# A change to a kernel

A Trainium2 kernel in raw Bass. Each change is traced through the code before it is run; then its result is given, and at the end why.

## The inputs

The reference program's inputs, by name, type and shape:

~~~text
x: float32 [16, 112, 256]
ctx_1024: float32 [16, 375, 256]
mask_Bx1xSxS2_if1: int32 [16, 1, 112, 375]
L0_attn_Wq: float32 [256, 256]
L0_attn_bq: float32 [256]
L0_attn_Wk: float32 [256, 256]
L0_attn_bk: float32 [256]
L0_attn_Wv: float32 [256, 256]
L0_attn_bv: float32 [256]
L0_attn_Wo: float32 [256, 256]
L0_xattn_Wq: float32 [256, 256]
L0_xattn_bq: float32 [256]
L0_xattn_Wk: float32 [256, 256]
L0_xattn_bk: float32 [256]
L0_xattn_Wv: float32 [256, 256]
L0_xattn_bv: float32 [256]
L0_xattn_Wo: float32 [256, 256]
L0_xattn_bo: float32 [256]
L0_ffn_gate_w: float32 [1024, 256]
L0_ffn_up_w: float32 [1024, 256]
L0_ffn_down_w: float32 [256, 1024]
L0_ffn_s_in: float32 [1]
L0_ffn_s_in_down: float32 [1]
~~~

## The kernel

This version passes the check below. Parts that the changes do not touch are left out, as marked.

~~~python
from contextlib import ExitStack
import concourse.bass as bass
from concourse import mybir
FP32, BF16, I32 = mybir.dt.float32, mybir.dt.bfloat16, mybir.dt.int32
RMAX = bass.bass_isa.ReduceOp.max
ALU, ACT, AX = mybir.AluOpType, mybir.ActivationFunctionType, mybir.AxisListType
# ... lines 7 to 13 stand in the diff
NE = D // P
HM = H // NE
# ... lines 16 to 19 left out
PEN = -(2.0 ** 100)
EPS = 1e-5
HALF = TOK // 2
SCALE = DH ** -0.5
# ... lines 24 to 30 left out
    def value(self):
        return self.n
# ... lines 33 to 40 left out
def wait(eng, sem, value):
    if isinstance(value, int) and value <= 0:
        return
    eng.wait_ge(sem, value)
def decoder_layer(nc, x, ctx_in, mask, a_wq, a_bq, a_wk, a_bk, a_wv, a_bv, a_wo,
                  c_wq, c_bq, c_wk, c_bk, c_wv, c_bv, c_wo, c_bo,
                  w_gate, w_up, w_down, s_in, s_in_down, out):
    with ExitStack() as stack:
        attention = ExitStack()
        def sb(name, shape, dt=FP32):
            return attention.enter_context(nc.sbuf_tensor(name, shape, dt))
        def keep(name, shape, dt=FP32):
            return stack.enter_context(nc.sbuf_tensor(name, shape, dt))
        def sem(name):
            return stack.enter_context(nc.semaphore(name))
        xsx = keep("xsx", [TOK, B, D + 2])
        xs, mv = xsx[:, :, 0:D], xsx[:, :, D:D + 2]
        identb = keep("identb", [P, P], BF16)
# ... lines 59 to 63 left out
        all_stats = sb("all_stats", [TOK, B, 6])
# ... lines 65 to 85 stand in the diff
        def pa(name, shape, dt=FP32):
            return one.enter_context(nc.psum_tensor("a_" + name, shape, dt))
        raw = sa("raw", [P, 4, NE, D])
        wqT, wkT, wvT, woT = (sa(n, [P, NE, D]) for n in ("wqT", "wkT", "wvT", "woT"))
# ... lines 90 to 96 stand in the diff
        qz, kT = sa("qz", [P, 3, 4, TOK]), sa("kT", [P, 3, NE, TOK])
        v, both = sa("v", [TOK, 4, NPAIR, 3, DH]), sa("both", [TOK, 3, DH])
        ex = sa("ex", [TOK, 4, 4, TOK])
        rden, oT = sa("rden", [P, NE, TOK]), sa("oT", [P, NE, TOK])
        wmax, gmax, glob, g6w, rgw = (sa(n, [P, 3]) for n in ("wmax", "gmax", "glob", "g6w", "rgw"))
        WC = FF
        WBK = WC // BLK
# ... lines 104 to 107 left out
        s_ps = pa("s_ps", [P, 4, 512])
# ... lines 109 to 120 left out
        LAG, WFIRST, WN = 2, 6, 6
# ... lines 122 to 130 left out
        with nc.Block() as block:
            @block.sync
            def _(sp):
# ... lines 134 to 157 left out
                sp.wait_ge(ld_c, 16 * 8)
            @block.gpsimd
            def _(pool):
# ... lines 161 to 168 stand in the diff
                made = 2
                def chain(ins):
                    nonlocal made
                    made += 1
                    ins.then_inc(s["made"], 1)
                    pool.wait_ge(s["made"], made)
# ... lines 175 to 181 left out
                pool.sem_inc(s["rows"], 1)
# ... lines 183 to 201 left out
                for col, q in ((0, TOK - 1), (1, 0)):
                    cells = mpad[:].rearrange("p g (j r) -> p (g j) r", r=32)[:, :, col:col + 1]
                    chain(pool.affine_select(out=cells, in_=cells, compare_op=ALU.not_equal, fill=NEG_SELF, base=-q,
                                             pattern=[[0, 16], [0, 1]], channel_multiplier=1))
                pool.sem_inc(s["aux"], 1)
                for g in range(1, 4):
                    pool.wait_ge(s["stats"], g + 1)
                    part = slice(g * XG, (g + 1) * XG)
# ... lines 210 to 221 stand in the diff
                        pool.wait_ge(s["xn"], t + 1)
# ... lines 223 to 353 left out
                def normal(b):
                    act.wait_ge(s["shift"], b // XG + 1)
                    wait(act, s["xnT_ps"], b - 1)
                    act.activation(xn[:, b % 2], xs[:, b, :], ACT.Identity, bias=mv[:, b, 0:1],
                                   scale=rstd[:, b, 0:1]).then_inc(s["xn"], 1)
# ... lines 359 to 494 left out
                def value(b):
                    for c in range(NE):
                        last = pe.matmul(v_ps, xnT[:, b % 2, c], wvT[:, c, :], start=(c == 0), stop=(c == NE - 1))
                    last.then_inc(s["v_ps"], 1)
# ... lines 499 to 544 left out
        NPT = NT // 2
        HC = 2 * FF
# ... lines 547 to 564 stand in the diff
        g6, rg = sb("g6", [P, 2]), sb("rg", [P, 2])
        g6_x = sb("g6_x", [P, XBK])
        rg_x = sb("rg_x", [P, XBK])
        x_unit, x_t = sb("x_unit", [P, 2 * D]), sb("x_t", [P, 2 * D])
        x_mag, x_r = sb("x_mag", [P, 2 * D], BF16), sb("x_r", [P, 2 * D], BF16)
        x_amax, x_sc, x_su, x_dq, x_inv = (sb("x_" + n, [P, XBK]) for n in ("amax", "sc", "su", "dq", "inv"))
        x_sm, x_sc8 = sb("x_sm", [P, XBK], BF16), sb("x_sc8", [P, XBK], BF16)
        qx = sb("qx", [P, NT, D], BF16)
        gateT, upT = sb("gateT", [P, NE, FF], BF16), sb("upT", [P, NE, FF], BF16)
        downT = sb("downT", [P, FF // P, D], BF16)
        unit = sb("unit", [P, 2, HC])
# ... lines 576 to 579 left out
        silu = sb("silu", [P, 2, FF])
        xT = sb("xT", [P, 2, NE, P], BF16)
        hT = sb("hT", [P, 2, FF // P, P], BF16)
# ... lines 583 to 598 stand in the diff
        def pair_values(rows, r, kc, h):
            return v[0:rows, r, kc, h // 2, h % 2:h % 2 + 2, :].rearrange("p s d -> p (s d)")
# ... lines 601 to 614 left out
        def pair_begun(n):
            return next((p for p in range(NPT - 1) if last_batch(p) + 2 == n), None)
# ... lines 617 to 633 stand in the diff
        stored = [sem(f"stored{r}") for r in range(2)]
# ... lines 635 to 650 stand in the diff
                for p in range(NPT):
                    sp.wait_ge(s["out"], p + 1)
                    sp.dma_start(rows[:, 2 * p:2 * p + 2, :], ores[:, p % 2]).then_inc(stored[p % 2], 16)
                for r in range(2):
                    sp.wait_ge(stored[r], 16 * ((NPT + 1 - r) // 2))
            @block.vector
            def _(dve):
# ... lines 658 to 660 left out
                dve.tensor_scalar(g6[:], gs[:], 1.0 / FP4_MAX, None, ALU.mult)
                link(dve.tensor_scalar(rg[:], gs[:], 1.0 + 2.0 ** -22, None, ALU.mult))
# ... lines 663 to 681 stand in the diff
                    wait(dve, s["pv"], 3 * b - 3)
                    for kc in range(NKC):
# ... lines 684 to 686 left out
                    last.then_inc(s["wide_read"], 1)
# ... lines 688 to 695 stand in the diff
                    wait(dve, s["y_ps"], b + 1)
                    wait(dve, s["biased"], b + 1)
                    dve.tensor_tensor(xs[:, b, :], small[0:TOK, 0:D], xs[:, b, :], ALU.add).then_inc(s["x2"], 1)
                def x_statistics(p):
                    dve.wait_ge(x_in[p], 16 * sum(tile // 2 == p for _, _, tile, _, _ in pieces()))
# ... lines 701 to 703 left out
                def x_variance(p):
                    for t in (2 * p, 2 * p + 1):
                        last = dve.bn_aggr(x_mv[:, t, :], x_stat[:, t, :])
                    link(last)
                    dve.tensor_scalar(x_varp[:, 2 * p:2 * p + 2], x_mv[:, 2 * p:2 * p + 2, 1], EPS, None, ALU.add
                                      ).then_inc(s["x_var"], 1)
                def x_shift(p):
                    dve.wait_ge(s["x_rstd"], p + 1)
                    dve.scalar_tensor_tensor(out=x_shift_t[:, 2 * p:2 * p + 2], in0=x_mv[:, 2 * p:2 * p + 2, 0], scalar=-1.0,
                                             in1=x_rstd[:, 2 * p:2 * p + 2], op0=ALU.mult, op1=ALU.mult
                                             ).then_inc(s["x_shift"], 1)
                def x_block_max(p):
                    dve.wait_ge(s["x_norm"], 2 * p + 2)
                    dve.tensor_reduce(x_amax[:], blocks(x_unit[:]), AX.X, ALU.max,
                                      apply_absolute_value=True).then_inc(s["x_amax"], 1)
                def x_inverse(p):
                    dve.wait_ge(s["x_dq"], p + 1)
                    wait(dve, s["x_t"], p)
                    dve.reciprocal(x_inv[:], x_dq[:]).then_inc(s["x_inv"], 1)
                def x_shifted(p):
                    dve.wait_ge(s["x_mag"], p + 1)
                    dve.scalar_tensor_tensor(out=x_t[:], in0=x_mag[:], scalar=FP4_SHIFT, in1=x_t[:],
                                             op0=ALU.max, op1=ALU.add).then_inc(s["x_sum"], 1)
# ... lines 727 to 731 left out
                    dve.tensor_scalar(x_r[:], x_r[:], FP4_MAX, -FP4_MAX, ALU.min, ALU.max).then_inc(s["x_r"], 1)
                def scales(p):
# ... lines 734 to 744 left out
                    dve.reciprocal(inv[:], b_dq).then_inc(s["inv"], 1)
                def hidden(p, a):
                    n = 2 * p + a + 1
                    dve.wait_ge(s["silu"], n)
# ... lines 749 to 755 stand in the diff
                    for a in range(2):
                        c = slice(a * FF, (a + 1) * FF)
# ... lines 758 to 765 left out
                def output(p):
                    dve.wait_ge(s["d_ps"], p + 1)
                    wait(dve, stored[p % 2], 16 * (p // 2))
                    dve.scalar_tensor_tensor(out=ores[:, p % 2], in0=y_ps, scalar=alpha[:, 2:3],
# ... lines 770 to 821 stand in the diff
                    if k < NPT:
                        hidden(k, 0)
# ... lines 824 to 834 stand in the diff
                    if k == 4:
                        x_inverse(NPT - 1)
# ... lines 837 to 843 left out
# ... lines 844 to 855 stand in the diff
                    act.activation(xn[:, b % 2], xs[:, b, :], ACT.Identity, bias=mv[:, b, 0:1],
                                   scale=rstd[:, b, 0:1]).then_inc(s["xn"], 1)
                def input_copy(q):
                    b, r, _ = q
# ... lines 860 to 862 left out
                def context_copy(q):
                    b, r, _ = q
                    wait(act, s["ctxT_ps"], b + 1)
                    wait(act, s["v_ps"], b - 1)
                    act.copy(ctxT[:, r], wide[:, :, 0:KEYS]).then_inc(s["wide_read"], 1)
# ... lines 868 to 895 stand in the diff
                    for a in range(2):
                        t = 2 * p + a
                        act.activation(x_unit[:, a * D:(a + 1) * D], xt[:, t, :], ACT.Identity,
                                       bias=x_shift_t[:, t:t + 1], scale=x_rstd[:, t:t + 1]).then_inc(s["x_norm"], 1)
                def x_magnitude(p):
                    act.wait_ge(s["x_t"], p + 1)
                    wait(act, s["x_r"], p)
                    act.activation(x_mag[:], x_t[:], ACT.Abs, scale=FP4_SHIFT).then_inc(s["x_mag"], 1)
                def input_T_copy(p):
                    act.wait_ge(s["xT_ps"], p + 1)
                    wait(act, s["up_ps"], 2 * p)
                    act.copy(xT[:], xT_ps).then_inc(s["xT"], 1)
                def gated(p, a):
# ... lines 909 to 915 stand in the diff
                    act.wait_ge(s["t"], 2 * p + a + 1)
                    act.activation(mag[:, c], unit_t[:, c], ACT.Abs, scale=FP4_SHIFT).then_inc(s["mag"], 1)
                def hidden_T_copy(p, a):
                    act.wait_ge(s["hT_ps"], 2 * p + a + 1)
                    wait(act, s["d_ps"], p)
                    act.copy(hT[:, a], hT_ps).then_inc(s["hT"], 1)
# ... lines 922 to 961 stand in the diff
# ... lines 962 to 968 left out
                    if k - 1 < NPT:
                        magnitude(k - 1, 0)
# ... lines 971 to 976 stand in the diff
                        x_magnitude(NPT - 1)
            @block.gpsimd
            def _(pool):
# ... lines 980 to 996 stand in the diff
                    pool.tensor_tensor(xs[:, b, :], xs[:, b, :], cbo[:], ALU.add).then_inc(s["biased"], 1)
                def x_deviation(p):
                    pool.wait_ge(s["x_var"], p + 1)
                    c = slice(2 * p, 2 * p + 2)
                    pool.tensor_tensor(x_rstd[:, c], x_varp[:, c], x_half[:, c], ALU.pow).then_inc(s["x_rstd"], 1)
# ... lines 1002 to 1011 left out
                    pool.tensor_tensor(x_dq[:], x_dq[:], rg_x[:], ALU.mult).then_inc(s["x_dq"], 1)
                def x_units(p):
                    pool.wait_ge(s["x_inv"], p + 1)
                    wait(pool, s["x_r"], p)
                    pool.tensor_tensor(blocks(x_t[:]), blocks(x_unit[:]), spread(x_inv[:], XBK), ALU.mult).then_inc(s["x_t"], 1)
# ... lines 1017 to 1029 left out
                def product(p):
                    pool.wait_ge(s["clipped"], p + 1)
                    wait(pool, s["hT_ps"], 2 * p - 2)
                    for a in range(2):
                        c, bs = slice(a * FF, (a + 1) * FF), slice(a * HBK // 2, (a + 1) * HBK // 2)
                        pool.tensor_tensor(blocks(qv[:, p % 2, c]), blocks(r16[:, c]), spread(sc8[:, p % 2, bs], HBK // 2),
                                           ALU.mult).then_inc(s["qh"], 1)
                pool.wait_ge(s["consts"], 1)
                for n in range(-1, B):
                    new, now, old = in_turn(n + 1), in_turn(n), in_turn(n - 1)
# ... lines 1040 to 1071 stand in the diff
                        x_units(NPT - 1)
# ... lines 1073 to 1075 left out
            def _(pe):
                acts, projects, wide_uses = Count(), Count(), Count()
                def small_free():
                    wait(pe, s["small_read"], acts.value())
                    wait(pe, s["x2"], projects.value())
# ... lines 1081 to 1109 stand in the diff
                        wait(pe, s["prob"], 3 * b + kc + 1)
# ... lines 1111 to 1122 stand in the diff
                    b, r, _ = q
# ... lines 1124 to 1130 left out
                def query(q):
                    small_free()
                    acts.n += 1
                    for m in range(NE):
                        for c in range(NE):
                            last = pe.matmul(small[:, m * TOK:(m + 1) * TOK], cq[:, c, m * P:(m + 1) * P],
# ... lines 1137 to 1144 stand in the diff
                            src = q_w[:, n, j * D + half * P:j * D + (half + 1) * P]
# ... lines 1146 to 1152 stand in the diff
                    wait(pe, in_ctx[r], 16 * half + 16)
# ... lines 1154 to 1159 left out
                def key(q, m):
                    if m == 0:
                        wide_free()
# ... lines 1163 to 1170 stand in the diff
                    for c in range(NE):
                        last = pe.matmul(wide[0:KP, kc // 2, (kc % 2) * D:(kc % 2 + 1) * D],
# ... lines 1173 to 1194 left out
                def gate(p, a):
                    n = 2 * p + a
                    if a == 0:
# ... lines 1198 to 1204 stand in the diff
                            last = pe.matmul(gate_ps[:, h, :], xT[:, a, c, :], gateT[:, c, h * 512:(h + 1) * 512],
                                             start=(c == 0), stop=(c == NE - 1))
                    last.then_inc(s["gate_ps"], 1)
# ... lines 1208 to 1234 left out
                        last.then_inc(s["d_ps"], 1)
# ... lines 1236 to 1287 stand in the diff
                head_outputs(final, 1, 1)
# ... lines 1289 to 1332 left out
~~~

## The check

Each version is built for the chip and then run in the instruction-level simulator with its race detector on. The run must end, and the outputs must be finite and agree with the reference within bounds. A version can fail by a data race, a semaphore race, a deadlock, NaN or inf, wrong values, a read of memory that it has not written, or a refusal by the build. The simulator fills memory that was never written with NaN and refuses most reads of bytes that still belong to an earlier tile. The race detector takes semaphore waits and drains, with what follows from them, as order. Queue order serves between TensorE's matmuls and transposes, except in the row-tile case below; on another engine it does not order a compute instruction's write after an earlier compute instruction's read, whatever the distance. It also counts as data races, when nothing orders them, two engines on one PSUM bank and 32-partition quadrant, reads included; two matmuls from different row tiles of one tiling mode into one bank and quadrant; and two Pool instructions in which different Q7 cores both read or both write the same 16 partitions, the cores being counted from each operand's start partition. A wait on an engine's compute instruction covers its earlier compute instructions. Most reads of SBUF or PSUM bytes last written under another tensor's name are refused, padding included.

## Change 1, to the kernel above

~~~diff
--- before.py
+++ after.py
@@ -7,7 +7,6 @@
 B, TOK, D = 16, 112, 256
 H, DH = 16, 16
 KEYS = 375
-GROUP = 4
 NKC, KP = 3, 125
 FF = 1024
 P = 128
@@ -65,21 +64,20 @@
         stats = all_stats[:, 0:2]
         rstd = sb("rstd", [TOK, B, 1])
         identf = sb("identf", [P, P])
-        own4 = sb("own4", [P, GROUP])
+        own2 = sb("own2", [P, 2])
         cq, ck, cv, cwo = (sb(n, [P, NE, D]) for n in ("cq", "ck", "cv", "cwo"))
         cbq, cbk = (sb(n, [P, NE]) for n in ("cbq", "cbk"))
         cbv, cbo = sb("cbv", [KP, D]), sb("cbo", [TOK, D])
         ctx_sb = sb("ctx_sb", [KP, 2, NKC, D])
-        mask_sb = sb("mask_sb", [P, 2, 2, KEYS], I32)
+        mask_sb = sb("mask_sb", [P, 2, KEYS], I32)
         def two_heads(ap):
             return ap.rearrange("p (n s d) -> p n s d", s=2, d=DH)
         in_ctx, in_mask = [sem(f"in_ctx{r}") for r in range(2)], [sem(f"in_mask{r}") for r in range(2)]
         def load_context(sp, b, r):
             sp.dma_start(ctx_sb[:, r], ctx_in[b].rearrange("(p c) e -> p c e", c=NKC)).then_inc(in_ctx[r], 16)
         def load_mask(sp, b, r):
-            halves = mask[b, 0].rearrange("(u t) k -> t u k", u=2)
             for n in range(2):
-                sp.dma_start(mask_sb[64 * n:64 * n + HALF, r], halves).then_inc(in_mask[r], 16)
+                sp.dma_start(mask_sb[64 * n:64 * n + HALF, r], mask[b, 0, n * HALF:(n + 1) * HALF]).then_inc(in_mask[r], 16)
         one = ExitStack()
         def sa(name, shape, dt=FP32):
             return one.enter_context(nc.sbuf_tensor("a_" + name, shape, dt))
@@ -90,7 +88,7 @@
         raw_w = sa("raw_w", [P, 3, 2 * FF])
         abq, abk, abv = (sa(n, [P, NE]) for n in ("bq", "bk", "bv"))
         bv_cols, bv_row = sa("bv_cols", [P, NE, TOK]), sa("bv_row", [TOK, D])
-        own2, bq_own = sa("own2", [P, 2]), sa("bq_own", [P, 2, NE])
+        bq_own = sa("bq_own", [P, 2, NE])
         aux, corner = sa("aux", [P, TOK], BF16), sa("corner", [P, 4, TOK], BF16)
         mpad, mT = sa("mpad", [TOK, 4, P], BF16), sa("mT", [P, 4, TOK], BF16)
         xn, xnT = sa("xn", [TOK, 2, D]), sa("xnT", [P, 2, NE, TOK])
@@ -161,8 +159,7 @@
                 pool.memset(identf[:], 0.0).then_inc(s["link_p"], 1)
                 pool.memset(identb[:], 0.0).then_inc(s["link_p"], 1)
                 pool.memset(own2[:], SCALE).then_inc(s["link_p"], 1)
-                pool.memset(own4[:], SCALE).then_inc(s["link_p"], 1)
-                pool.wait_ge(s["link_p"], 4)
+                pool.wait_ge(s["link_p"], 3)
                 for m in (identf, identb):
                     pool.affine_select(out=m[:], in_=m[:], compare_op=ALU.not_equal, fill=1.0, base=0,
                                        pattern=[[-1, P]], channel_multiplier=1).then_inc(s["made"], 1)
@@ -210,12 +207,6 @@
                     pool.tensor_tensor(rstd[:, part, 0], varp[:, part], minus_half[:, part], ALU.pow
                                        ).then_inc(s["rstd"], 1)
                     pool.wait_ge(s["rstd"], g + 1)
-                for n in range(2):
-                    rows = own4[n * 64:(n + 1) * 64]
-                    chain(pool.affine_select(out=rows, in_=rows, compare_op=ALU.is_ge, fill=0.0, base=0,
-                                             pattern=[[-DH, GROUP]], channel_multiplier=1))
-                    chain(pool.affine_select(out=rows, in_=rows, compare_op=ALU.is_ge, fill=0.0, base=DH - 1,
-                                             pattern=[[DH, GROUP]], channel_multiplier=-1))
                 pool.wait_ge(s["bv_row"], 1)
                 for t in range(B + LAG + 1):
                     if t < B:
@@ -547,18 +538,18 @@
         HBK, XBK = HC // BLK, 2 * D // BLK
         xn = sb("xn", [TOK, 2, D])
         xnT = sb("xnT", [P, 2, NE, TOK])
-        qz4 = sb("qz4", [P, 2, NE, GROUP, TOK])
+        qz = sb("qz", [P, 2, NE, 2, TOK])
         qT = sb("qT", [P, 2, NE, TOK])
         kT = sb("kT", [P, 2, NE, KEYS])
         v = sb("v", [P, 2, NKC, NPAIR, 3, DH])
         work = sb("work", [P, NKC * NPAIR * TOK * 2])
         ex2 = work[:].rearrange("p (k n t s) -> p k n t s", k=NKC, n=NPAIR, s=2)
         oT = sb("oT", [P, 2, NE, TOK])
-        negmax = sb("negmax", [P, 2, HALF], BF16)
+        negmax = sb("negmax", [P, TOK], BF16)
         den = sb("den", [P, NKC, TOK])
         rden = sb("rden", [P, NKC, TOK])
         ctxT = sb("ctxT", [P, 2, NE, KEYS])
-        pen = sb("pen", [P, 2, 2, NKC, KP], BF16)
+        pen = sb("pen", [P, 2, NKC, KP], BF16)
         xt = sb("xt", [P, NT, D])
         x_stat, x_mv = sb("x_stat", [P, NT, 6]), sb("x_mv", [P, NT, 2])
         x_varp, x_rstd, x_shift_t, x_half = (sb(n, [P, NT]) for n in ("x_varp", "x_rstd", "x_sh", "x_half"))
@@ -583,16 +574,20 @@
         ores = sb("ores", [P, 2, 2, D])
         inv = sb("b_inv", [P, HBK])
         sm, sc8 = sb("b_sm", [P, HBK], BF16), sb("b_sc8", [P, 2, HBK], BF16)
-        scores = [attention.enter_context(nc.psum_tensor(f"scores{i}", [P, 2, 512], FP32)) for i in range(2)]
+        scores = attention.enter_context(nc.psum_tensor("scores", [P, 4, 512], FP32))
         head_out = attention.enter_context(nc.psum_tensor("head_out", [P, 512], FP32))
         small = attention.enter_context(nc.psum_tensor("small", [P, 512], FP32))
         wide = attention.enter_context(nc.psum_tensor("wide", [P, 2, 512], FP32))
-        gate_ps, up_ps = scores
+        gate_ps, up_ps = scores[:, 0:2], scores[:, 2:4]
         xT_ps = wide[:, 0].bitcast(BF16)[:, 0:2 * D].rearrange("p (a c t) -> p a c t", a=2, c=NE)
         hT_ps = wide[:, 1].bitcast(BF16).rearrange("p (c t) -> p c t", c=FF // P)
-        wT_ps = small[:].bitcast(BF16)
         y_ps = small[:].rearrange("p (a d) -> p a d", a=2)
         b_amax, b_sc, b_su, b_dq = (head_out[:, n * HBK:(n + 1) * HBK] for n in range(4))
+        def wT_ps(i):
+            return scores[:, i % 4].bitcast(BF16)
+        def weight_half(i):
+            dst = (gateT, upT, downT)[i // 2][:].rearrange("p a b -> p (a b)")
+            return dst[:, i % 2 * FF:(i % 2 + 1) * FF]
         def pair_output(h):
             c, j = h // 2 // 4, h // 2 % 4
             return head_out[32 * j:32 * j + 32, c * TOK:(c + 1) * TOK]
@@ -617,17 +612,13 @@
         def in_turn(b):
             return (b, b % 2, b // 2) if 0 <= b < B else None
         WT = 6
-        def weight_pieces(b):
-            return max(0, min(b - 1, WT))
-        def query_reads(b):
-            return 2 * b + 2 + weight_pieces(b)
         def values_read(b):
             return 3 * b + 3
         s = {n: sem("c_" + n) for n in (
             "xn", "biased", "pen", "xnT_ps", "small_read", "q_ps", "qz",
             "ctxT_ps", "wide_read", "k_ps", "v_ps", "s_ps", "max", "sm_ps", "exp", "rden", "prob",
             "pv", "oT", "y_ps", "x2", "wT_ps", "link_d", "link_p",
-            "consts", "x_var", "x_rstd", "x_shift", "x_norm", "x_amax", "x_dq", "x_inv", "x_t", "x_mag", "x_sum", "x_r", "x_q",
+            "w_act", "w_dve", "consts", "x_var", "x_rstd", "x_shift", "x_norm", "x_amax", "x_dq", "x_inv", "x_t", "x_mag", "x_sum", "x_r", "x_q",
             "xT_ps", "xT", "gate_ps", "up_ps", "silu", "hidden", "inv", "t", "mag", "clipped", "qh",
             "hT_ps", "hT", "d_ps", "out")}
         x_in = [sem(f"x_in{p}") for p in range(NPT)]
@@ -635,16 +626,16 @@
         with nc.Block() as block:
             @block.sync
             def _(sp):
-                for n in range(B + 1):
+                for n in range(B + 2):
                     if n + 1 >= 2 and n + 1 < B:
                         wait(sp, s["ctxT_ps"], n)
                         load_context(sp, n + 1, (n + 1) % 2)
                         wait(sp, s["pen"], n)
                         load_mask(sp, n + 1, (n + 1) % 2)
-                    if n >= 1:
-                        sp.wait_ge(s["x2"], n)
+                    if n >= 2:
+                        sp.wait_ge(s["x2"], n - 1)
                         for b, row, tile, off, rows in pieces():
-                            if b == n - 1:
+                            if b == n - 2:
                                 sp.dma_start(xt[off:off + rows, tile, :], xs[row:row + rows, b, :]
                                              ).then_inc(x_in[tile // 2], 16)
                 rows = out.rearrange("b t d -> (b t) d").rearrange("(n p) d -> p n d", p=P)
@@ -663,19 +654,24 @@
                 link(dve.reciprocal(rg[:], rg[:]))
                 dve.tensor_scalar(g6_x[:], g6[:, 0:1].to_broadcast([P, XBK]), 1.0, None, ALU.mult)
                 dve.tensor_scalar(rg_x[:], rg[:, 0:1].to_broadcast([P, XBK]), 1.0, None, ALU.mult).then_inc(s["consts"], 1)
-                def unit_max(q, kc, u):
-                    b, r, _ = q
-                    wait(dve, s["s_ps"], 6 * b + 2 * kc + u + 1)
-                    dve.tensor_reduce(negmax[0:KP, u, :],
-                                      scores[u][0:KP, :, 0:HM * HALF].rearrange("p a (h t) -> p t a h", h=HM),
+                def weight_piece(i):
+                    dve.wait_ge(s["wT_ps"], i + 1)
+                    dve.tensor_copy(weight_half(i), wT_ps(i)).then_inc(s["w_dve"], 1)
+                def key_max(q, kc):
+                    b, r, _ = q
+                    wait(dve, s["s_ps"], 3 * b + kc + 1)
+                    dve.tensor_reduce(negmax[0:KP, :],
+                                      scores[0:KP, :, 0:4 * TOK].rearrange("p j (h t) -> p t j h", h=4),
                                       AX.XY, ALU.max, negate=True).then_inc(s["max"], 1)
                 def head_sum(q, kc, u):
                     b, r, _ = q
                     half = slice(u * HALF, (u + 1) * HALF)
-                    wait(dve, s["exp"], 6 * b + 2 * kc + u + 1)
+                    wait(dve, s["exp"], 6 * b + 2 * kc + 2)
                     link(dve.tensor_reduce(den[0:KP, kc, half], ex2[0:KP, kc, :, half, :].rearrange("p g t s -> p t g s"),
                                            AX.XY, ALU.add))
-                    dve.reciprocal(rden[0:KP, kc, half], den[0:KP, kc, half]).then_inc(s["rden"], 1)
+                def inverse(q, kc):
+                    b, r, _ = q
+                    dve.reciprocal(rden[0:KP, kc, :], den[0:KP, kc, :]).then_inc(s["rden"], 1)
                 def values(q):
                     b, r, _ = q
                     wait(dve, s["v_ps"], b + 1)
@@ -688,8 +684,8 @@
                 def penalty(q):
                     b, r, half = q
                     wait(dve, in_mask[r], 32 * half + 32)
-                    wait(dve, s["s_ps"], 6 * b - 6)
-                    dve.tensor_scalar(pen[:, r], mask_sb[:, r].rearrange("t u (p c) -> t u c p", c=NKC), 0, PEN,
+                    wait(dve, s["s_ps"], 3 * b - 3)
+                    dve.tensor_scalar(pen[:, r], mask_sb[:, r].rearrange("t (p c) -> t c p", c=NKC), 0, PEN,
                                       ALU.is_equal, ALU.mult).then_inc(s["pen"], 1)
                 def residual(q):
                     b, r, _ = q
@@ -749,7 +745,7 @@
                     dve.wait_ge(s["up_ps"], n)
                     wait(dve, s["t"], 2 * p - 2)
                     dve.scalar_tensor_tensor(
-                        out=unit[:, p % 2, a * FF:(a + 1) * FF].rearrange("p (c f) -> p c f", c=2), in0=up_ps[:],
+                        out=unit[:, p % 2, a * FF:(a + 1) * FF].rearrange("p (c f) -> p c f", c=2), in0=up_ps,
                         scalar=alpha[:, 1:2], in1=silu[:, a].rearrange("p (c f) -> p c f", c=2),
                         op0=ALU.mult, op1=ALU.mult).then_inc(s["hidden"], 1)
                 def rounded(p):
@@ -770,52 +766,56 @@
                                              in1=xt[:, 2 * p:2 * p + 2, :], op0=ALU.mult, op1=ALU.add
                                              ).then_inc(s["out"], 1)
                 for n in range(-1, B):
-                    new, now, old = in_turn(n + 1), in_turn(n), in_turn(n - 1)
+                    new, now, old, older = (in_turn(n + i) for i in (1, 0, -1, -2))
                     first, second, third = pair_begun(n), pair_begun(n - 1), pair_begun(n - 2)
+                    if old:
+                        head_sum(old, 2, 0)
                     if now:
-                        unit_max(now, 0, 0)
+                        key_max(now, 0)
                     if old:
                         head_sum(old, 2, 1)
-                    if third is not None:
-                        x_shifted(third)
+                        inverse(old, 2)
+                    if older:
+                        residual(older)
+                    if second is not None:
+                        x_shift(second)
                     if now:
-                        unit_max(now, 0, 1)
+                        values(now)
+                        key_max(now, 1)
                         head_sum(now, 0, 0)
-                        values(now)
+                        head_sum(now, 0, 1)
+                        inverse(now, 0)
                     if first is not None:
                         x_statistics(first)
                     if second is not None:
                         x_block_max(second)
+                    if third is not None:
+                        x_shifted(third)
                     if now:
-                        unit_max(now, 1, 0)
-                        head_sum(now, 0, 1)
+                        head_sum(now, 1, 0)
+                        key_max(now, 2)
+                        head_sum(now, 1, 1)
+                        inverse(now, 1)
                     if new:
                         penalty(new)
+                    if first is not None:
+                        x_variance(first)
                     if second is not None:
                         x_inverse(second)
-                    if now:
-                        unit_max(now, 1, 1)
-                        head_sum(now, 1, 0)
                     if third is not None:
                         x_rounded(third)
-                    if now:
-                        unit_max(now, 2, 0)
-                        head_sum(now, 1, 1)
-                    if first is not None:
-                        x_variance(first)
-                    if now:
-                        unit_max(now, 2, 1)
-                        head_sum(now, 2, 0)
-                    if old:
-                        residual(old)
-                    if first is not None:
-                        x_shift(first)
+                    if n < 0:
+                        for i in range(1, WT, 2):
+                            weight_piece(i)
                 final = in_turn(B - 1)
+                head_sum(final, 2, 0)
                 head_sum(final, 2, 1)
-                x_block_max(NPT - 2)
+                inverse(final, 2)
+                residual(in_turn(B - 2))
+                x_shift(NPT - 2)
                 hidden(0, 0)
                 hidden(0, 1)
-                x_inverse(NPT - 2)
+                x_block_max(NPT - 2)
                 residual(final)
                 for k in range(1, NPT + 1):
                     scales(k - 1)
@@ -824,11 +824,12 @@
                     if k >= 3:
                         output(k - 3)
                     if k == 1:
-                        x_shifted(NPT - 2)
-                        x_rounded(NPT - 2)
+                        x_inverse(NPT - 2)
                         x_statistics(NPT - 1)
                         x_variance(NPT - 1)
                     if k == 2:
+                        x_shifted(NPT - 2)
+                        x_rounded(NPT - 2)
                         x_shift(NPT - 1)
                     if k == 3:
                         x_block_max(NPT - 1)
@@ -844,12 +845,12 @@
                 output(NPT - 1)
             @block.scalar
             def _(act):
-                def unit_exp(q, kc, u):
-                    b, r, _ = q
-                    wait(act, s["sm_ps"], 6 * b + 2 * kc + u + 1)
+                def half_exp(q, kc, i):
+                    b, r, _ = q
+                    wait(act, s["sm_ps"], 6 * b + 2 * kc + i + 1)
                     wait(act, s["pv"], 3 * b + kc - 2)
-                    act.activation(ex2[0:KP, kc, :, u * HALF:(u + 1) * HALF, :].rearrange("p (a g) t s -> p a g s t", a=2),
-                                   scores[u][0:KP, :, 0:HM * HALF].rearrange("p a (g s t) -> p a g s t", s=2, t=HALF),
+                    act.activation(ex2[0:KP, kc, 4 * i:4 * i + 4].rearrange("p (j m) t s -> p j m s t", m=NE),
+                                   scores[0:KP, 2 * i:2 * i + 2, 0:4 * TOK].rearrange("p j (m s t) -> p j m s t", m=NE, s=2),
                                    ACT.Exp).then_inc(s["exp"], 1)
                 def normal(b):
                     wait(act, s["xnT_ps"], b - 1)
@@ -868,28 +869,26 @@
                 def queries(q):
                     b, r, _ = q
                     wait(act, s["q_ps"], b + 1)
-                    wait(act, s["qz"], 2 * b - 2)
+                    wait(act, s["qz"], b - 1)
                     for m in range(NE):
                         last = act.activation(qT[:, r, m], small[:, m * TOK:(m + 1) * TOK],
                                               ACT.Identity, bias=cbq[:, m:m + 1])
                     last.then_inc(s["small_read"], 1)
                 def weight_piece(i):
-                    dst = (gateT, upT, downT)[i // 2][:].rearrange("p a b -> p (a b)")
                     act.wait_ge(s["wT_ps"], i + 1)
-                    act.copy(dst[:, i % 2 * FF:(i % 2 + 1) * FF], wT_ps).then_inc(s["small_read"], 1)
+                    act.copy(weight_half(i), wT_ps(i)).then_inc(s["w_act"], 1)
                 def output_copy(q):
                     b, r, _ = q
                     wait(act, s["pv"], 3 * b + 3)
                     wait(act, s["y_ps"], b - 1)
                     act.copy(oT[:, r].rearrange("p g t -> p (g t)"), head_out[:, 0:NE * TOK]).then_inc(s["oT"], 1)
-                def keys(q):
-                    b, r, _ = q
-                    wait(act, s["k_ps"], b + 1)
-                    wait(act, s["s_ps"], 6 * b - 6)
-                    for m in range(NE):
-                        last = act.activation(kT[:, r, m], wide[:, m, 0:KEYS], ACT.Identity,
-                                              bias=cbk[:, m:m + 1])
-                    last.then_inc(s["wide_read"], 1)
+                def keys(q, m):
+                    b, r, _ = q
+                    wait(act, s["k_ps"], 2 * b + m + 1)
+                    wait(act, s["s_ps"], 3 * b - 3)
+                    last = act.activation(kT[:, r, m], wide[:, m, 0:KEYS], ACT.Identity, bias=cbk[:, m:m + 1])
+                    if m == NE - 1:
+                        last.then_inc(s["wide_read"], 1)
                 def x_normal(p):
                     act.wait_ge(s["x_shift"], p + 1)
                     wait(act, s["x_t"], p)
@@ -909,7 +908,7 @@
                     n = 2 * p + a
                     act.wait_ge(s["gate_ps"], n + 1)
                     wait(act, s["hidden"], n - 1)
-                    act.activation(silu[:, a].rearrange("p (c f) -> p c f", c=2), gate_ps[:], ACT.Silu,
+                    act.activation(silu[:, a].rearrange("p (c f) -> p c f", c=2), gate_ps, ACT.Silu,
                                    scale=alpha[:, 0:1]).then_inc(s["silu"], 1)
                 def magnitude(p, a):
                     c = slice(a * FF, (a + 1) * FF)
@@ -922,40 +921,40 @@
                 normal(0)
                 for n in range(-1, B):
                     new, now, old = in_turn(n + 1), in_turn(n), in_turn(n - 1)
-                    first, second = pair_begun(n), pair_begun(n - 1)
+                    second, third = pair_begun(n - 1), pair_begun(n - 2)
                     if now:
-                        unit_exp(now, 0, 0)
+                        half_exp(now, 0, 0)
+                        half_exp(now, 0, 1)
                     if new:
                         input_copy(new)
+                        context_copy(new)
+                    if third is not None:
+                        x_magnitude(third)
+                    if second is not None:
+                        x_normal(second)
                     if now:
-                        unit_exp(now, 0, 1)
+                        half_exp(now, 1, 0)
+                        half_exp(now, 1, 1)
                     if new:
-                        context_copy(new)
                         queries(new)
-                    if now:
-                        unit_exp(now, 1, 0)
-                        unit_exp(now, 1, 1)
+                        keys(new, 0)
                     if old:
                         output_copy(old)
-                    if new and 1 <= n + 1 <= WT:
-                        weight_piece(n)
+                    if new:
+                        keys(new, 1)
+                    if n < 0:
+                        for i in range(0, WT, 2):
+                            weight_piece(i)
                     if now:
-                        unit_exp(now, 2, 0)
-                    if new:
-                        keys(new)
-                        if n + 2 < B:
-                            normal(n + 2)
-                    if second is not None:
-                        x_magnitude(second)
-                    if now:
-                        unit_exp(now, 2, 1)
-                    if first is not None:
-                        x_normal(first)
+                        half_exp(now, 2, 0)
+                        half_exp(now, 2, 1)
+                    if n + 2 < B:
+                        normal(n + 2)
                 input_T_copy(0)
                 gated(0, 0)
                 gated(0, 1)
                 output_copy(in_turn(B - 1))
-                x_magnitude(NPT - 2)
+                x_normal(NPT - 2)
                 input_T_copy(1)
                 for k in range(1, NPT + 2):
                     if k < NPT:
@@ -971,6 +970,8 @@
                         magnitude(k - 1, 1)
                     if 1 <= k < NPT - 1:
                         input_T_copy(k + 1)
+                    if k == 1:
+                        x_magnitude(NPT - 2)
                     if k == 2:
                         x_normal(NPT - 1)
                     if k == 4:
@@ -980,17 +981,16 @@
                 link = Links(pool, s["link_p"])
                 def normalise(q, kc):
                     b, r, _ = q
-                    wait(pool, s["rden"], 6 * b + 2 * kc + 2)
+                    wait(pool, s["rden"], 3 * b + kc + 1)
                     over = rden[0:KP, kc, :].unsqueeze(1).unsqueeze(3).to_broadcast([KP, NPAIR, TOK, 2])
                     pool.tensor_tensor(ex2[0:KP, kc], ex2[0:KP, kc], over, ALU.mult).then_inc(s["prob"], 1)
                 def own_queries(q):
                     b, r, _ = q
-                    wait(pool, s["s_ps"], 6 * b - 6)
-                    wait(pool, s["small_read"], query_reads(b))
-                    for m in range(NE):
-                        pool.tensor_tensor(qz4[:, r, m], qT[:, r, m].unsqueeze(1).to_broadcast([P, GROUP, TOK]),
-                                           own4[:].unsqueeze(2).to_broadcast([P, GROUP, TOK]),
-                                           ALU.mult).then_inc(s["qz"], 1)
+                    wait(pool, s["s_ps"], 3 * b - 3)
+                    wait(pool, s["small_read"], 2 * b + 2)
+                    pool.tensor_tensor(qz[:, r], qT[:, r].unsqueeze(2).to_broadcast([P, NE, 2, TOK]),
+                                       own2[:].unsqueeze(1).unsqueeze(3).to_broadcast([P, NE, 2, TOK]),
+                                       ALU.mult).then_inc(s["qz"], 1)
                 def output_bias(q):
                     b, r, _ = q
                     pool.wait_ge(s["xn"], b + 1)
@@ -1040,32 +1040,33 @@
                     first, second, third = pair_begun(n), pair_begun(n - 1), pair_begun(n - 2)
                     if old:
                         normalise(old, 2)
+                    if now:
+                        normalise(now, 0)
                     if second is not None:
                         x_scales(second)
-                    if now:
-                        normalise(now, 0)
                     if new:
                         own_queries(new)
                         output_bias(new)
+                    if now:
+                        normalise(now, 1)
                     if second is not None:
                         x_units(second)
                     if third is not None:
                         x_product(third)
                     if first is not None:
                         x_deviation(first)
-                    if now:
-                        normalise(now, 1)
                 normalise(in_turn(B - 1), 2)
                 x_scales(NPT - 2)
-                x_units(NPT - 2)
                 for k in range(1, NPT + 2):
                     if k >= 2:
                         product(k - 2)
                     if k - 1 < NPT:
                         units(k - 1)
                     if k == 1:
+                        x_units(NPT - 2)
+                        x_deviation(NPT - 1)
+                    if k == 2:
                         x_product(NPT - 2)
-                        x_deviation(NPT - 1)
                     if k == 3:
                         x_scales(NPT - 1)
                     if k == 4:
@@ -1081,29 +1082,33 @@
                 def wide_free():
                     wait(pe, s["wide_read"], wide_uses.value())
                     wide_uses.n += 1
-                def score(q, kc, u):
-                    b, r, _ = q
-                    wait(pe, s["exp"], 6 * b + 2 * kc + u - 1)
-                    for n in range(2):
-                        pe.matmul(scores[u][0:KP, n, 0:HM * HALF], pen[64 * n:64 * n + HALF, r, u, kc, :],
-                                  identb[64 * n:64 * n + HALF, 64 * n:64 * n + HALF].unsqueeze(1).to_broadcast([HALF, HM, HALF]),
-                                  start=True, stop=False, skip_group_check=True)
+                def score(q, kc):
+                    b, r, _ = q
+                    wait(pe, s["exp"], 6 * b + 2 * kc - 1)
+                    for i, (n, j) in enumerate(((0, 0), (1, 1), (0, 2), (1, 3), (0, 1), (1, 0), (0, 3), (1, 2))):
+                        if i == 2:
+                            wait(pe, s["exp"], 6 * b + 2 * kc)
+                        pe.matmul(scores[0:KP, j, 0:4 * TOK].rearrange("p (a t) -> p a t", t=TOK)[:, :, n * HALF:(n + 1) * HALF],
+                                  pen[64 * n:64 * n + HALF, r, kc, :],
+                                  identb[64 * n:64 * n + HALF, 64 * n:64 * n + HALF].unsqueeze(1).to_broadcast([HALF, 4, HALF]),
+                                  start=(i < 4), stop=False, skip_group_check=True)
                     for m in range(NE):
-                        for n in range(2):
-                            rows = slice(64 * n, 64 * n + 64)
-                            last = pe.matmul(scores[u][0:KP, n, m * GROUP * HALF:(m + 1) * GROUP * HALF],
+                        for j in range(4):
+                            rows = slice(32 * j, 32 * j + 32)
+                            last = pe.matmul(scores[0:KP, j, m * 2 * TOK:(m + 1) * 2 * TOK],
                                              kT[rows, r, m, kc * KP:(kc + 1) * KP],
-                                             qz4[rows, r, m, :, u * HALF:(u + 1) * HALF],
+                                             qz[rows, r, m].rearrange("p s t -> p (s t)"),
                                              start=False, stop=False, skip_group_check=True)
                     last.then_inc(s["s_ps"], 1)
-                def less_max(q, kc, u):
-                    b, r, _ = q
-                    wait(pe, s["max"], 6 * b + 2 * kc + u + 1)
-                    for m in range(NE):
-                        last = pe.matmul(scores[u][0:KP, m, 0:HM * HALF], identb[0:KP, 0:KP],
-                                         negmax[0:KP, u, :].unsqueeze(1).to_broadcast([KP, HM, HALF]),
+                def less_max(q, kc):
+                    b, r, _ = q
+                    wait(pe, s["max"], 3 * b + kc + 1)
+                    for j in range(4):
+                        last = pe.matmul(scores[0:KP, j, 0:4 * TOK], identb[0:KP, 0:KP],
+                                         negmax[0:KP, :].unsqueeze(1).to_broadcast([KP, 4, TOK]),
                                          start=False, stop=True, skip_group_check=True)
-                    last.then_inc(s["sm_ps"], 1)
+                        if j % 2:
+                            last.then_inc(s["sm_ps"], 1)
                 def head_outputs(q, kc, chunk):
                     b, r, _ = q
                     if chunk == 0:
@@ -1111,12 +1116,12 @@
                         wait(pe, s["wide_read"], values_read(b))
                         if kc == 0:
                             wait(pe, s["oT"], b)
-                    for h in range(chunk * HM, (chunk + 1) * HM):
-                        c, n, g = h // HM, h % HM // GROUP, h % GROUP // 2
-                        last = pe.matmul(pair_output(h), pair_values(KP, r, kc, h),
-                                         ex2[0:KP, kc, n * GROUP + c * 2 + g, :, h % 2],
-                                         start=(kc == 0 and h < H // NE and h % 2 == 0),
-                                         stop=(kc == NKC - 1 and h % 2 == 1), skip_group_check=True)
+                    for n in range(2):
+                        for j in range(4):
+                            h = chunk * HM + 2 * j + n
+                            last = pe.matmul(pair_output(h), pair_values(KP, r, kc, h), ex2[0:KP, kc, 2 * j + chunk, :, n],
+                                             start=(kc == 0 and chunk == 0 and n == 0),
+                                             stop=(kc == NKC - 1 and n == 1), skip_group_check=True)
                     if chunk == NE - 1:
                         last.then_inc(s["pv"], 1)
                 def input_T(q):
@@ -1137,8 +1142,8 @@
                                              xnT[:, q[1], c, :], start=(c == 0), stop=(c == NE - 1))
                     last.then_inc(s["q_ps"], 1)
                 def weight_T(i):
-                    small_free()
-                    acts.n += 1
+                    if i >= 4:
+                        pe.wait_ge(s["w_dve"] if i % 2 else s["w_act"], (i - 4) // 2 + 1)
                     n, half = i // 2, i % 2
                     for j in range(FF // P):
                         if n < 2:
@@ -1146,7 +1151,7 @@
                         else:
                             m, c = half * 4 + j // 2, j % 2
                             src = q_w[:, n, c * FF + m * P:c * FF + (m + 1) * P]
-                        last = pe.transpose(wT_ps[:, j * P:(j + 1) * P], src, identb[:])
+                        last = pe.transpose(wT_ps(i)[:, j * P:(j + 1) * P], src, identb[:])
                     last.then_inc(s["wT_ps"], 1)
                 def context_T(q):
                     b, r, half = q
@@ -1163,8 +1168,7 @@
                     for c in range(NE):
                         last = pe.matmul(wide[:, m, 0:KEYS], ck[:, c, m * P:(m + 1) * P],
                                          ctxT[:, q[1], c, :], start=(c == 0), stop=(c == NE - 1))
-                    if m == NE - 1:
-                        last.then_inc(s["k_ps"], 1)
+                    last.then_inc(s["k_ps"], 1)
                 def value(q, kc):
                     if kc == 0:
                         wide_free()
@@ -1198,7 +1202,6 @@
                         pe.wait_ge(s["xT"], p + 1)
                     if n == 0:
                         pe.wait_ge(s["exp"], 6 * B - 1)
-                        wait(pe, s["small_read"], acts.value())
                     wait(pe, s["silu"], n)
                     for h in range(2):
                         for c in range(NE):
@@ -1236,52 +1239,51 @@
                 for n in range(-1, B):
                     new, now, old = in_turn(n + 1), in_turn(n), in_turn(n - 1)
                     if now:
-                        wait(pe, s["qz"], 2 * n + 2)
+                        wait(pe, s["qz"], n + 1)
                         wait(pe, s["pen"], n + 1)
                         wait(pe, s["wide_read"], wide_uses.value())
-                        score(now, 0, 0)
+                        if n == 0:
+                            pe.wait_ge(s["w_act"], WT // 2)
+                            pe.wait_ge(s["w_dve"], WT // 2)
+                        score(now, 0)
+                        value(now, 0)
+                        value(now, 1)
+                        less_max(now, 0)
+                        value(now, 2)
                     if old:
                         head_outputs(old, 1, 0)
                         head_outputs(old, 1, 1)
                     if now:
-                        value(now, 0)
-                        less_max(now, 0, 0)
-                        score(now, 0, 1)
-                        value(now, 1)
-                        value(now, 2)
+                        score(now, 1)
                     if new:
                         input_T(new)
-                    if now:
-                        less_max(now, 0, 1)
-                        score(now, 1, 0)
+                        context_T(new)
+                    if n < 0:
+                        for i in range(4):
+                            weight_T(i)
                     if new:
-                        context_T(new)
                         query(new)
                     if now:
-                        less_max(now, 1, 0)
-                        score(now, 1, 1)
+                        less_max(now, 1)
+                    if new:
+                        key(new, 0)
                     if old:
                         head_outputs(old, 2, 0)
-                    if new:
-                        key(new, 0)
                     if now:
-                        less_max(now, 1, 1)
-                        score(now, 2, 0)
+                        score(now, 2)
                     if old:
                         head_outputs(old, 2, 1)
                     if new:
                         key(new, 1)
-                    if new and 1 <= n + 1 <= WT:
-                        weight_T(n)
+                    if n < 0:
+                        for i in range(4, WT):
+                            weight_T(i)
                     if now:
-                        less_max(now, 2, 0)
-                        score(now, 2, 1)
+                        less_max(now, 2)
+                        head_outputs(now, 0, 0)
+                        head_outputs(now, 0, 1)
                     if old:
                         project(old)
-                    if now:
-                        head_outputs(now, 0, 0)
-                        less_max(now, 2, 1)
-                        head_outputs(now, 0, 1)
                 final = in_turn(B - 1)
                 x_T(0)
                 head_outputs(final, 1, 0)
~~~

### Trace

1. The diff, hunk by hunk.
 - `GROUP` and `own4` go. `own2` moves from the first phase to `attention` scope.
 - `mask_sb` becomes `[P, 2, KEYS]`, and `load_mask` puts tokens 56n..56n+55 at partitions 64n.
 - Pool setup drops one memset (`link_p` wait 3) and four `own4` selects.
 - `qz4` becomes `qz [P,2,NE,2,TOK]`, `negmax` becomes `[P,TOK]`, and `pen` loses its u dimension.
 - `scores` is one four-bank tensor. `gate_ps` and `up_ps` are its halves, and `wT_ps(i)` is bank i%4.
 - `w_act` and `w_dve` are new. The `s_ps`, `max`, `rden` and `qz` counts halve, and `k_ps` doubles.
 - SP stores xs one turn later.
 - DVE, ACT, Pool and PE loops are reordered, with new `key_max`, `half_exp`, `inverse`, `score`, `less_max` and `weight_T`.

2. Space. PSUM is 4 + 1 + 1 + 2 = 8 banks, as before. SBUF shrinks: `qz` is 3584 bytes against 7168, and `mask_sb` is 3000 against 6000. The added `own2` column pair is small. No room problem.

3. `own2`. It is filled by `pool.memset(own2[:], SCALE)`. The select lines that finish it are left out; they already served `bq_own`. Its scope outlives the first phase, so `own_queries` reads bytes written under its own name.

4. Mask. Two DMAs of [56,375] each add 16, and `penalty` waits `32 * half + 32`. Partitions 56..63 and 120..127 are read by `mask_sb[:, r]` as before; whatever initialises them is in left-out lines. Reuse of `pen[r]` waits `s_ps >= 3*b - 3`, which is all three scores of batch b-2.

5. Head mapping. Bank j, column block m*224 + s*112 holds head 8m+2j+s. `half_exp` i writes pairs 4i..4i+3, that is pair 2j+m. `head_outputs` reads `ex2[0:KP, kc, 2 * j + chunk, :, n]` for h = chunk*8+2j+n, and the indices agree. Its only clearing matmuls are chunk 0, n=0 at kc 0, one per output quadrant. Chunk 1 uses other columns whose bits are then clear.

6. Reuse of `scores` across kc. `score(b,kc)` waits `exp >= 6b+2kc-1` before banks 0 and 1, and `6b+2kc` at i==2 before banks 2 and 3. For b=0, kc=1 these are 1 and 2, matching the two `half_exp` increments. `key_max` finished earlier, since `less_max` waited for `max`. `sm_ps` rises after j=1 and j=3, so ACT reads banks 0,1 while PE writes 2,3. `negmax` has one buffer, and `key_max(kc+1)` waits on a score issued behind `less_max(kc)`. That wait covers the earlier read.

7. Inside one `score`, which matmuls share a bank? The pen loop runs (n,j) = (0,0),(1,1),(0,2),(1,3),(0,1),(1,0),(0,3),(1,2). The operands are `pen[64 * n:64 * n + HALF, ...]` and `identb[64 * n:64 * n + HALF, ...]`: K=56 starting at partition 0 or 64. These are two row tiles of one 64-row mode. The output is `scores[0:KP, j, ...]`: 125 partitions, all four quadrants.
 - Bank 0: i=0 from row tile 0, i=5 from row tile 64.
 - Bank 1: i=1 from tile 64, i=4 from tile 0.
 - Bank 2: i=2 from tile 0, i=7 from tile 64.
 - Bank 3: i=3 from tile 64, i=6 from tile 0.
 The columns are disjoint (n*56..n*56+55 of each 112), but the bank and quadrant are the same.

8. Does anything order i=0 before i=5? The only wait inside is `wait(pe, s["exp"], 6 * b + 2 * kc)` at i==2. It concerns ACT's earlier reads, not a matmul of this loop. No pen matmul increments a semaphore; the first increment is `last.then_inc(s["s_ps"], 1)` after all sixteen. At b=0, kc=0 the exp target is 0, so `wait` returns without emitting anything. The Trainium skill (PSUM) says different row tiles may not access the same bank at the same time and that software must synchronise them.

9. Could completion in program order close this? The Trainium skill (TensorE) reports matmuls starting and completing in program order, but also that matmuls on distinct row groups run concurrently, starting about 4 ns apart. With 224 columns each, tile 64 has two earlier matmuls to stream before i=5, so an actual overlap with i=0 may be avoided by the staggering. That is timing, not a wait, and the check does not credit queue order across row tiles. The removed code gave each row tile its own bank: `scores[u][0:KP, n, ...]` took only rows 64n for pen and for keys. That separation is lost here.

10. Key matmuls afterwards. Rows 32j go to bank j for both m, so one 32-row tile per bank. `less_max` has K=125, one full-height tile. Neither adds a conflict within its mode.

11. Weights. `weight_T(4)` waits `w_act >= 1` (piece 0) and `weight_T(5)` waits `w_dve >= 1` (piece 1), which free banks 0 and 1. At n=0 both counts must reach 3 before `score`, so no old reader remains.

12. `rden` and `kT`. `inverse(b,kc)` follows head sums on `exp(b,kc)`, which waited `pv >= 3b+kc-2`; that pv followed the `prob` of batch b-1, so Pool has read the old `rden`. `keys(b,m)` waits `k_ps >= 2b+m+1`, and the key matmul for m=1 writes the other wide bank while ACT reads bank 0.

13. Progress, turn n. PE `score(now,1)` needs `exp(now,0)`, which needs pv(n-1,0) from the end of turn n-1. `input_T(new)` needs `residual(older)`, which DVE issues before `key_max(now,1)`. `head_outputs(old,2)` needs `normalise(old,2)`, first on Pool, after `inverse(old,2)`. ACT `output_copy(old)` needs pv after `score(now,2)`, whose exp(now,1) was issued earlier. At n=-1 `weight_T(4)` follows key(new,1), so ACT reaches its pieces. No cycle appears.

14. Tail. Pair 5 begins at n=15 (last batch 13). Its shift, normal, block max, inverse, shifted and rounded steps then follow in order up to k=2. SP runs n to 17, storing batch 15 after `x2 >= 16`. Nothing stalls.

15. Weighing. Arithmetic, counts and progress close on the printed lines. The pen matmuls do not: two row tiles of one mode write each score bank with no semaphore between them, from the first score on. The expected failure is a PSUM data race. The doubt is whether the staggered issue order earns credit.

Verdict before the run: it fails with a data race (chance of passing: 27 in 100).

### Result

The version failed with a data race.

~~~text
PsumBankConflict: PSUM bank conflict (core 0): PE WRITE(scores) and the earlier PE WRITE(scores) both use PSUM bank 1, partitions 0-31, and nothing orders them: the earlier instruction is PE instruction #1268 and engine PE is only synchronized with PE instructions through #1266. PSUM collision: two Tensor Engine matmuls from different row tiles (stationary operands at SBUF partitions 64 and 0, tiling mode 64x128) write the same PSUM bank quadrant (partitions 0-124 and 0-124) without ordering. The PE array runs different row tiles of one tiling mode concurrently; on trn2 this is NRT error 1004 (PSUM_COLLISION) at 4 or more fp32 columns per matmul and silently wrong sums at 1-2 columns.
Prior Instruction I-5045 :  PE Matmult out=[dt.float32@scores_set+568:[[2048, 125], [112, 4], [1, 56]]] in=[dt.bfloat16@identb_set+8256:[[128, 56], [0, 4], [1, 56]], dt.bfloat16@pen_set+48000:[[750, 56], [1, 125]]] start_tensor_calc=True stop_tensor_calc=False tile_size=(64, 128) tile_position=(64, 0) 
Current Instruction I-5048 :  PE Matmult out=[dt.float32@scores_set+512:[[2048, 125], [112, 4], [1, 56]]] in=[dt.bfloat16@identb_set:[[128, 56], [0, 4], [1, 56]], dt.bfloat16@pen_set:[[750, 56], [1, 125]]] start_tensor_calc=False stop_tensor_calc=False tile_size=(64, 128) tile_position=(0, 0) 
~~~

## Trying a fix

Steps 7 and 8 found this fault. The message shows I-5045 at `tile_position=(64, 0)` and I-5048 at `tile_position=(0, 0)`, both with `tile_size=(64, 128)`: the i=1 and i=4 pen matmuls on bank 1. The repair makes every pen matmul full height, so no bank sees two row tiles.

~~~diff
--- before.py
+++ after.py
@@ -1090,6 +1090,6 @@
                             wait(pe, s["exp"], 6 * b + 2 * kc)
                         pe.matmul(scores[0:KP, j, 0:4 * TOK].rearrange("p (a t) -> p a t", t=TOK)[:, :, n * HALF:(n + 1) * HALF],
-                                  pen[64 * n:64 * n + HALF, r, kc, :],
-                                  identb[64 * n:64 * n + HALF, 64 * n:64 * n + HALF].unsqueeze(1).to_broadcast([HALF, 4, HALF]),
+                                  pen[:, r, kc, :],
+                                  identb[:, 64 * n:64 * n + HALF].unsqueeze(1).to_broadcast([P, 4, HALF]),
                                   start=(i < 4), stop=False, skip_group_check=True)
                     for m in range(NE):
~~~

With K=128 both writers of a bank use the same full-height tile, so queue order serves. The chosen `identb` columns are zero outside their own 56 rows, and `penalty` writes all 128 rows of `pen` as 0 or the finite `PEN`, so the extra rows add zero. Counts and space stay unchanged. The risks are the padding of `mask_sb`, whose initialisation is likely in left-out lines, and a second fault hidden behind the first; the traced counts make a pass more likely. Chance of passing: 84 in 100.

The patched version passed the check.

The pass confirms that full-height pen matmuls remove the reported conflict and that reading all 128 rows of `pen` is accepted; the patched version was not run on a chip. The patch cures the fault and gives up the possible overlap of two 64-row tiles in different banks. "No bank sees two row tiles" holds for pen matmuls only: bank j also takes key matmuls from the 32-row tile at 32j, in another tiling mode.

## Why change 1 failed

The rule is in the message and in the Trainium skill's PSUM page: different row tiles of one tiling mode need software ordering on a shared bank and quadrant, and queue order does not supply it. Before the change, `scores[u][0:KP, n, ...]` gave each 64-row tile its own bank.

The page reports error 1004, measured, for such writes, while the TensorE page says that matmuls start and complete in program order. The earlier matmul may be over before the later one starts, so harm on a chip is unclear.

The trace in hindsight. Steps 7 and 8 decided it, and both hold. Step 8 argues through the bank 0 pair, i=0 and i=5, but the reported pair comes one matmul sooner.

The result settles step 15's doubt for the check: staggered issue earns no credit. It leaves actual overlap on a chip open.

Steps 3 and 4 rest partly on left-out setup, step 13 on the left-out body of `input_T`, and step 14 on `last_batch`. The pass of the patched version bears out their conclusions for the check, and shows that no second fault was hidden behind the first.

To carry over. When a PSUM layout is regrouped for matmuls with K below 128, list for each bank and quadrant the start partition of every stationary operand; two row tiles of one mode that share a bank and quadrant need a semaphore wait or a drain between them, even at disjoint columns, unless each gets its own bank or, as in the patch, both matmuls become full height.
